# A change to a kernel

A Trainium2 kernel in raw Bass. Each change is traced through the code before it is run; then its result is given, and at the end why.

## The inputs

From the reference program:

~~~python
kernel_name = 'mk_xattn_ffn_d4_seqx_r8_a664a6'
~~~

The reference program's inputs, by name, type and shape:

~~~text
x: float32 [8, 128, 128]
ctx_1024: float32 [8, 128, 128]
mask_Bx1xSxS2_bk0: bool [8, 1, 128, 128]
L0_xattn_Wq: float32 [128, 128]
L0_xattn_Wk: float32 [128, 128]
L0_xattn_Wv: float32 [128, 128]
L0_xattn_Wo: float32 [128, 128]
L0_ffn_Ws: float32 [128, 8]
L0_ffn_bs: float32 [8]
L0_ffn_W1: float32 [8, 128, 512]
L0_ffn_b1: float32 [8, 512]
L0_ffn_W2: float32 [8, 512, 128]
L0_ffn_b2: float32 [8, 128]
L1_xattn_W_q: float32 [128, 128]
L1_xattn_W_k: float32 [128, 128]
L1_xattn_W_v: float32 [128, 128]
L1_xattn_W_proj: float32 [128, 128]
L1_xattn_b_proj: float32 [128]
L1_ffn_w_gate: float32 [384, 128]
L1_ffn_w_up: float32 [384, 128]
L1_ffn_w_down: float32 [128, 384]
L2_xattn_Wq: float32 [128, 128]
L2_xattn_bq: float32 [128]
L2_xattn_Wkv: float32 [128, 256]
L2_xattn_bkv: float32 [256]
L2_xattn_Wo: float32 [128, 128]
L2_xattn_bo: float32 [128]
L2_ffn_centroids: float32 [8, 128]
L2_ffn_ln_g: float32 [8, 128]
L2_ffn_ln_b: float32 [8, 128]
L2_ffn_W1: float32 [8, 128, 512]
L2_ffn_b1: float32 [8, 512]
L2_ffn_W2: float32 [8, 512, 128]
L2_ffn_b2: float32 [8, 128]
L3_xattn_Wq: float32 [16, 128, 8]
L3_xattn_bq: float32 [16, 8]
L3_xattn_Wk: float32 [16, 128, 8]
L3_xattn_bk: float32 [16, 8]
L3_xattn_Wv: float32 [16, 128, 8]
L3_xattn_bv: float32 [16, 8]
L3_xattn_Wo: float32 [128, 128]
L3_xattn_bo: float32 [128]
L3_ffn_routers: float32 [4, 128, 16]
L3_ffn_W1: float32 [16, 128, 512]
L3_ffn_W2: float32 [16, 512, 128]
~~~

## The kernel

This version passes the check below. Parts that the changes do not touch are left out, as marked.

~~~python
import concourse.bass as bass
from concourse import mybir
from contextlib import ExitStack
F32 = mybir.dt.float32
BF16 = mybir.dt.bfloat16
I32 = mybir.dt.int32
U32 = mybir.dt.uint32
U8 = mybir.dt.uint8
ALU = mybir.AluOpType
ACT = mybir.ActivationFunctionType
AX = mybir.AxisListType
P = 128
B = 8
D = 128
H, DH = 16, 8
ROWS = 16
# ... lines 17 to 20 left out
F = 512
FC = F // P
QF = 384
QC = QF // P
E8, E16 = 8, 16
# ... lines 26 to 33 left out
ORDER = [g for n in range(GS) for g in (n, GS + 2 * n, GS + 2 * n + 1)]
ORDER8 = ORDER[0:3 * (E8 * SB // P)] + list(range(GS + 2 * (E8 * SB // P), NG))
CAP = 128
RW = 2 * P + 4
PAD_ID = B * P
OLD = [B, NG, NG, NG]
FIRST = NG - 3
NT = 4
# ... lines 42 to 45 left out
EPS = 1e-5
MAGIC = 1.5 * 2.0 ** 23
OWN = 4096.0
QMAX = 32767.0
# ... lines 50 to 65 left out
        self.layer, self.kind, self.E, self.nb = layer, kind, E, nb
        self.before, self.par = before, par
        self.logits, self.exps, self.route = logits, exps, route
# ... lines 69 to 72 left out
M0 = Mix(0, "gelu", E8, B, 0, (0, 0), 0, 0, None)
# ... lines 74 to 78 left out
EARLY = 3
TIE = -(2.0 ** -25)
def build(nc, a, out):
    ctx = ExitStack()
    with ctx:
        def sb(name, shape, dt=F32):
            return ctx.enter_context(nc.sbuf_tensor(name, shape, dt))
        sems = {}
        def S(name):
            if name not in sems:
                sems[name] = ctx.enter_context(nc.semaphore(name))
            return sems[name]
# ... lines 91 to 93 left out
        xn = sb("xn", [P, B, D])
# ... lines 95 to 100 left out
        rs = sb("rs", [P, H])
# ... lines 102 to 108 left out
        probs = scr[:, 4096:5120].rearrange("p (b e k) -> p b e k", b=B, e=E8)
# ... lines 110 to 129 left out
        ident = sb("ident", [P, P])
# ... lines 131 to 137 left out
        ind = sb("ind", [P, 2, 2, HC * P], BF16)
        half = sb("half", [P, B])
# ... lines 140 to 147 stand in the diff
        wraw = big[:, 2 * E8 * F:2 * E8 * F + 1280].rearrange("p (n d) -> p n d", n=10)
        wqr = big[:, 2 * E8 * F + 1280:2 * E8 * F + 2432].rearrange("p (n k) -> p n k", n=3)
# ... lines 150 to 158 left out
        b8 = sb("b8", [E8, F])
# ... lines 160 to 162 left out
        bs8 = sb("bs8", [P, E8])
        lg = sb("lg", [P, NG * E16])
        lt = sb("lt", [P, NG * E16])
        ohb = sb("ohb", [P, (NG + 1) * E16], BF16)
        r1 = sb("r1", [P, NG])
# ... lines 168 to 171 left out
        before = sb("before", [P, E16 + 1])
# ... lines 173 to 193 left out
        wrest = sb("wrest", [P, NG])
# ... lines 195 to 213 left out
        xn2 = scr[:, 2048:3072].rearrange("p (b d) -> p b d", b=B)
# ... lines 215 to 245 left out
        xn_d = nc.dram_tensor("xn_d", (B * P + P, D), F32, kind="Internal").ap()
        ya_d = nc.dram_tensor("ya_d", (B * P + NG * P, D), F32, kind="Internal").ap()
        yb_d = nc.dram_tensor("yb_d", (B * P + NG * P, D), F32, kind="Internal").ap()
        xr_d = nc.dram_tensor("xr_d", (B * P + P, RW), F32, kind="Internal").ap()
# ... lines 250 to 258 left out
        wrc = sb("wrc", [P, 36])
        am = sb("am", [P, 7])
# ... lines 261 to 266 stand in the diff
        psum = ctx.enter_context(nc.psum_tensor("psum", [P, 8, 512], F32))
        bank = [psum[:, n, :] for n in range(8)]
# ... lines 269 to 280 left out
        def pool_rstd(pool, link, n, i):
            t = slice(PARTS[n][i].start, PARTS[n][i].stop)
            pool.wait_ge(S("var_ready"), part(n, i))
            if n == XL[1]:
                link(pool, pool.tensor_tensor(rstd[:, t], mv[:, t, 1], eps1[:, t], ALU.add))
# ... lines 286 to 300 stand in the diff
            for i in tiles:
                if i == KB and L in OB:
# ... lines 303 to 317 left out
        def act_attention(act, L):
            n0 = B * L
            def copies(dst, src_sem, done, row, which):
                for n in which:
                    h, c = n // 2, n % 2
                    act.wait_ge(S(src_sem), 4 * L + n + 1)
                    act.activation(dst[:, c, 4 * h:4 * h + 4, :].rearrange("p b k -> p (b k)"), bank[4 + n],
                                   ACT.Identity, bias=bcol[:, row, c:c + 1]).then_inc(S(done), 1)
# ... lines 326 to 331 left out
            def copy_oU(i):
# ... lines 333 to 335 left out
                act.activation(oU[:, :], bank[6], ACT.Copy).then_inc(S("oU_copied"), 1)
            def copy_oT(i):
                act.wait_ge(S("oT_ps"), n0 + i + 1)
                act.activation(oT[:, :], outs(i)[:, 0:P], ACT.Copy).then_inc(S("oT_copied"), 1)
            copies(KT, "k_ps", "k_copied", 4 + L, range(4))
            for n in range(2):
                act.wait_ge(S("xnT_ps"), 2 * XT[L] + n + 1)
                act.activation(xnT[:, 512 * n:512 * n + 512], bank[6 * n], ACT.Copy).then_inc(S("xnT_copied"), 1)
# ... lines 344 to 358 left out
        def tile_stats(dve, tiles, src):
            for b in tiles:
                last = dve.bn_stats(stats[:, b, :], src[:, b, :])
            return last
        def part_variance(dve, link, n, i, last):
            link(dve, last)
            for b in PARTS[n][i]:
                last = dve.bn_aggr(mv[:, b, :], stats[:, b, :])
            last.then_inc(S("var_ready"), 1)
        def normalise_tiles(dve, n, i, src, dst, tiles):
            dve.wait_ge(S("rstd_ready"), part(n, i))
            for b in tiles:
                dve.tensor_scalar(dst[:, b, :], src[:, b, :], mv[:, b, 0:1], rstd[:, b:b + 1],
                                  ALU.subtract, ALU.mult).then_inc(S("xn_ready"), 1)
# ... lines 373 to 378 left out
        def dve_values(dve, L):
            if L > 0:
                dve.wait_ge(S("ld_bo"), 16 * 5)
            for n in range(2):
                dve.wait_ge(S("v_ps"), 2 * L + n + 1)
                src = bank[2 + n].rearrange("p (b h d) -> p b h d", b=4, h=H)
                dst = Va[:, 4 * n:4 * n + 4, :, 0:DH]
                if L in VB:
                    for b in range(4):
                        last = dve.tensor_tensor(dst[:, b], src[:, b],
                                                 bv[:, VB[L], :].rearrange("p (h d) -> p h d", h=H), ALU.add)
                else:
                    last = dve.tensor_copy(dst, src)
            last.then_inc(S("v_copied"), 1)
        def dve_attention(dve, link, L):
# ... lines 394 to 416 left out
            def residual(i):
# ... lines 418 to 421 left out
                dve.tensor_tensor(xi, xi, outs(i)[:, P:2 * P], ALU.add).then_inc(S("x_res"), 1)
            def centre_router():
                E = ROUTERS[L].shape[-1]
# ... lines 425 to 443 left out
            if L == 0:
# ... lines 445 to 450 stand in the diff
                        link(dve, dve.tensor_reduce(unmasked[:, :].unsqueeze(2), fill[:, :, :], AX.X, ALU.max))
                    dve.tensor_tensor(fill[:, :, :], fill[:, :, :], unmasked[:, :].unsqueeze(2).to_broadcast([P, B, P]),
                                      ALU.subtract).then_inc(S("fill_ready"), 1)
# ... lines 454 to 458 left out
                if i >= B:
                    dve.wait_ge(S("x_res"), n0 + i - 2)
                    last = tile_stats(dve, [i - 3], x)
# ... lines 462 to 476 left out
                if 2 < i < B:
                    dve.wait_ge(S("x_res"), n0 + i - 2)
                    last = tile_stats(dve, [i - 3], x)
# ... lines 480 to 487 left out
            dve.wait_ge(S("x_res"), n0 + B)
            part_variance(dve, link, n, 1, tile_stats(dve, [B - 1], x))
            if L not in CHOICE:
# ... lines 491 to 497 stand in the diff
                pe.matmul(bank[b], identb[:, :], spareb, start=True, stop=True)
# ... lines 499 to 509 left out
        def pe_attention(pe, L):
# ... lines 511 to 518 left out
            if L == 3:
                pe.wait_ge(S("y_ready"), M0.nb + M1.nb)
                pe.wait_ge(S("hT_copied"), M0.nb + M1.nb)
# ... lines 522 to 700 left out
            def sum_router():
                pe.wait_ge(S("consts"), 3)
                pe.wait_ge(*{0: (S("ld_b0"), 64), 2: (S("late_copied"), 2), 3: (S("ld_rw16"), 16)}[L])
                E = ROUTERS[L].shape[-1]
                pe.matmul(bank[4][:, 256:256 + E], ones[:, :], ROUTERS[L], start=True, stop=True
                          ).then_inc(S("xT_ps"), 1)
            def logits(k):
                E = ROUTERS[L].shape[-1]
# ... lines 709 to 810 left out
        def dve_blocks(dve, link, m, hots, chosen):
# ... lines 812 to 822 left out
            def hidden(j):
                e = expert(dve, m, j)
                dve.wait_ge(S("h_ps"), n0 + j + 1)
                bias = b1r[:, bass.ds(e, 1), :].rearrange("p a f -> p (a f)")
                if due(n0 + j):
                    dve.wait_ge(S("h_ready"), n0 + j)
                dve.tensor_tensor(hb[:, :], bank[1], bias, ALU.add).then_inc(S("hb_ready"), 1)
            def outputs(j, p):
                e = expert(dve, m, j)
                bias = b2r[:, e, :]
# ... lines 833 to 838 left out
                dve.tensor_tensor(ys[:, p, :], bank[3][:, 0:D], bias, ALU.add).then_inc(S("y_ready"), 1)
# ... lines 840 to 856 left out
        def pe_prefix(pe, E, own_marked=False):
# ... lines 858 to 869 left out
        def dve_softmax(dve, link, k, E, bias):
            v = lambda t: t[:, 0:B * E].rearrange("p (b e) -> p b e", b=B)
            dve.wait_ge(S("logits"), k.logits + 1)
            dve.wait_ge(S("rstd_ready"), part(XL[0] + 1, 1))
            link(dve, dve.tensor_tensor(v(lg), v(bank[4]), rstd[:, :].unsqueeze(2).to_broadcast([P, B, E]), ALU.mult))
            link(dve, dve.tensor_tensor(v(lg), v(lg), bias.unsqueeze(1).to_broadcast([P, B, E]), ALU.add))
            link(dve, dve.tensor_reduce(r1[:, 0:B].unsqueeze(2), v(lg), AX.X, ALU.max))
            dve.tensor_tensor(v(lg), v(lg), r1[:, 0:B].unsqueeze(2).to_broadcast([P, B, E]), ALU.subtract
                              ).then_inc(S("logits_shifted"), 1)
# ... lines 879 to 893 stand in the diff
            pe.wait_ge(S("fill_ready"), 2)
            pe.wait_ge(S("late_copied"), 2)
# ... lines 896 to 921 left out
            for e in range(3):
                pick(e)
                if e > 0:
# ... lines 925 to 932 stand in the diff
            link(dve, dve.memset(lowf[:, 0:1], 0.0))
# ... lines 934 to 939 stand in the diff
            dve.wait_ge(S("probsT"), 1)
# ... lines 941 to 972 left out
            dve.memset(psum[:, 6:8, :], 0.0).then_inc(S("sums_clear"), 1)
# ... lines 974 to 1004 left out
            dve.wait_ge(S("combined"), M0.nb)
# ... lines 1006 to 1010 left out
        def pool_choice(pool, link):
# ... lines 1012 to 1018 left out
            link(pool, pool.tensor_scalar(eps1[:, :], unmasked[:, :], -2.0 ** 20, EPS, ALU.mult, ALU.add))
            link(pool, pool.iota(toki, [[1, B * P]], 0, 0))
            pool.tensor_copy(tokf, toki).then_inc(S("tokens_numbered"), 1)
            pool.tensor_copy(same.rearrange("p (e k) -> p e k", e=HC), hmask[:, :].unsqueeze(2).to_broadcast([P, HC, ROWS])
                             ).then_inc(S("tokens_numbered"), 1)
# ... lines 1024 to 1030 stand in the diff
            link(pool, pool.tensor_copy(tv[:, :, :, 3], prest))
            link(pool, pool.tensor_tensor(prest, prest, tv[:, :, :, 3], ALU.subtract))
            pool.tensor_copy(tv[:, :, :, 4], prest).then_inc(S("tokens_numbered"), 1)
            pool.wait_ge(S("xn_stored"), 16)
# ... lines 1035 to 1049 left out
        def pe_later_weights(pe):
            pe.wait_ge(S("ld_wt"), 64)
            for n in range(4):
                ins = pe.transpose(bank[2][:, P * n:P * n + P], wraw[:, 6 + n, :], ident[:, :])
            ins.then_inc(S("late_ps"), 1)
            pe.wait_ge(S("ld_e8w"), 48)
# ... lines 1056 to 1061 stand in the diff
                    ins = pe.transpose(bank[[0, 1, 5][n]][:, P * t:P * t + P], wqr[:, n, P * t:P * t + P], ident[:, :])
                ins.then_inc(S("late_ps"), 1)
        def act_later_weights(act):
            act.wait_ge(S("late_ps"), 1)
            for n, dst in enumerate((wq[:, 1, :, 0:DH], wk[:, 1, :, 0:DH])):
                act.activation(dst, bank[2][:, P * n:P * n + P].rearrange("p (h d) -> p h d", h=H), ACT.Copy)
            act.activation(wv[:, 1, :], bank[2][:, 2 * P:3 * P], ACT.Copy)
            act.activation(wo[:, 1, :], bank[2][:, 3 * P:4 * P], ACT.Copy).then_inc(S("late_copied"), 1)
# ... lines 1070 to 1072 left out
            act.activation(rw[:, 1, :], bank[3][:, 2 * E8:3 * E8], ACT.Copy).then_inc(S("late_copied"), 1)
            for n in range(3):
                act.wait_ge(S("late_ps"), n + 3)
                act.activation(wqT[:, n, :], bank[[0, 1, 5][n]][:, 0:QF], ACT.Copy).then_inc(S("late_copied"), 1)
        def act_keep(act):
            act.wait_ge(S("late_ps"), 6)
            act.activation(keepT[:, :, :], psum[:, 2:4, :].rearrange("p a (b q) -> p (a b) q", b=4), ACT.Copy, scale=-1.0 / FILL, bias=1.0).then_inc(S("late_copied"), 1)
        def scale_of(k):
            return qs[:, k, :] if k < 3 else qo[:, k - 3, :]
        def dve_scale(dve, link, k, unit=None):
# ... lines 1083 to 1087 left out
            by = 1.0 / QMAX if unit is None else am[:, 4:5]
# ... lines 1089 to 1096 left out
        def pe_scale(pe, k):
            pe.wait_ge(S("row_max"), k + 1)
            pe.matmul(bank[7][:, 0:P], am[:, 6:7].to_broadcast([P, P]), ident[:, :], start=True, stop=True
                      ).then_inc(S("max_all_ps"), 1)
        def dve_quantised(dve, link):
            dve.memset(magic, MAGIC)
            dve.memset(unmagic, -MAGIC)
            dve.wait_ge(S("xn_ready"), 32)
            dve.tensor_reduce(am[:, 6:7], xn[:, :, :].rearrange("p b d -> p (b d)"), AX.X, ALU.max,
                              apply_absolute_value=True).then_inc(S("row_max"), 1)
# ... lines 1107 to 1110 left out
            dve.tensor_scalar(h0, h0, MAGIC, None, ALU.subtract).then_inc(S("xnT_copied"), 1)
            dve.wait_ge(S("act_scaled"), 1)
            dve.tensor_scalar(h1, h1, MAGIC, None, ALU.subtract).then_inc(S("xnT_copied"), 1)
            def row_max_products(which):
                for n in range(6):
                    dve.wait_ge(S("gu_ps"), 6 * which + n + 1)
                    c, k, h = GU[n] if which == 0 else GU[n // 2 + 3 * (n % 2)]
                    last = dve.tensor_reduce(rs[:, n:n + 1], bank[k], AX.X, ALU.max, apply_absolute_value=True)
                link(dve, last)
# ... lines 1120 to 1152 stand in the diff
                link(dve, dve.tensor_scalar(v, v, qw[:, 1:2], MAGIC, ALU.mult, ALU.add))
                dve.tensor_scalar(v, v, MAGIC, None, ALU.subtract).then_inc(S("o_whole"), 1)
# ... lines 1155 to 1160 left out
        def act_quantised(act):
            act.activation(spare[:, :], half[:, 0:1], ACT.Sigmoid)
            act.wait_ge(S("xnT_ps"), 6)
            act.wait_ge(S("q_scale"), 1)
            act.activation(xnT[:, 512:1024], bank[1], ACT.Identity, scale=scale_of(0)[:, 1:2], bias=magic
                           ).then_inc(S("act_scaled"), 1)
            act.wait_ge(S("gu_ps"), 6)
# ... lines 1168 to 1190 stand in the diff
            act.wait_ge(S("b1_folded_ps"), 2)
            act.activation(nb1[:, 0:FC, :], b1p, ACT.Copy, scale=-1.0)
            act.wait_ge(S("b1z_clear"), 1)
# ... lines 1194 to 1205 stand in the diff
        def pool_quantised(pool):
            pool.memset(hT[:, :], 0.0).then_inc(S("b1z_clear"), 1)
            pool.memset(hs[:, :], 0.0).then_inc(S("b1z_clear"), 1)
# ... lines 1209 to 1229 stand in the diff
                    ins = pe.matmul(bank[6][:, E8 * c:E8 * c + E8], b1rows[:, P * c:P * c + P], ident[0:E8, 0:E8],
                                    start=True, stop=True)
                ins.then_inc(S("b1_folded_ps"), 1)
            def fold_b2(experts):
                y = bank[6][0:E8, P:P + D]
                for e in experts:
# ... lines 1236 to 1260 left out
            for c in range(QC):
                if c == 0:
                    pe.wait_ge(S("gate_taken"), 1)
                else:
                    pe.wait_ge(S("gate2_taken"), c)
# ... lines 1266 to 1275 stand in the diff
            unread(pe, 5, 3)
            pe_scale(pe, 4)
            fold_b2(range(E8 - 2, E8))
            for c, n in ((0, 0), (0, 1), (1, 0), (2, 0), (1, 1), (2, 1)):
# ... lines 1280 to 1283 left out
                else:
                    pe.wait_ge(S("act_scaled"), 4)
# ... lines 1286 to 1355 left out
        def act_routed(act):
            def normalise_again(i):
                act.wait_ge(S("norm2_ready"), i + 1)
                for b in PARTS[XL[2] + 1][i]:
                    act.activation(xn2[:, b, :], x[:, b, :], ACT.Identity, scale=s2[:, b:b + 1], bias=m2[:, b:b + 1]
                                   ).then_inc(S("xn2_ready"), 1)
            normalise_again(0)
            for n in range(2):
                act.wait_ge(S("ohT_ps"), n + 1)
                act.activation(ohT[:, 512 * n:512 * n + 512], bank[6 + n][0:E8, :], ACT.Copy).then_inc(S("ohT_copied"), 1)
            normalise_again(1)
            for n, dst in enumerate((hs, hT)):
                act.wait_ge(S("bias_ps"), n + 1)
                act.activation(dst[:, :], bank[6 + n], ACT.Copy).then_inc(S("bias_copied"), 1)
            act.wait_ge(S("ld_e2"), 16 * (1 + FC))
            def hidden(g):
# ... lines 1372 to 1375 left out
                act.activation(hsg[:, g % 2, :], bank[1 + g % 2], ACT.Copy).then_inc(S("h_ready"), 1)
            def outputs(g):
                act.wait_ge(S("y_ps"), chain_group(-1, g) + 1)
                act.activation(ysg[:, g, :], bank[[5, 7][g % 2]][:, 0:D], ACT.Copy).then_inc(S("y_ready"), 1)
            act_steps(act, -1, hidden, outputs)
# ... lines 1381 to 1386 stand in the diff
            if li == 0:
                act.wait_ge(S("ld_e3"), 16 * (1 + FC))
# ... lines 1389 to 1394 left out
            def outputs(g):
# ... lines 1396 to 1398 left out
                act.activation(rows[:, g, 0:D], bank[[5, 7][g % 2]][:, 0:D], ACT.Copy,
                               scale=wslot[:, ORDER[g]:ORDER[g] + 1]).then_inc(S("y_ready"), 1)
            act_steps(act, li, hidden, outputs if li < NT - 1 else None)
        def pool_routed(pool):
            k = M1
            pool.wait_ge(S("group1_ready"), k.route + 1)
            pool.tensor_tensor(tokg[:, :, :, :], group1[:, :, :].unsqueeze(2).to_broadcast([P, B, 2, NG]),
# ... lines 1406 to 1412 stand in the diff
                    pool.wait_ge(S("xsT_ps"), chain_group(-1, g - 3) + 1)
                pool.indirect_dma_start(xsg[:, g % XG, :], None, xn_d[0:B * P + P, :],
# ... lines 1415 to 1423 left out
            def plus(n):
                xv, xnv = (t[:, 4 * (n % 2):4 * (n % 2) + 4, :].rearrange("p b d -> p (b d)") for t in (x, xn))
                if n < 2:
                    pool.wait_ge(S("xn_ready"), 6 * B)
# ... lines 1428 to 1438 left out
        def pool_layer(pool, link, li):
            k = LAY[li + 1]
            nt = OLD[li]
            pool.wait_ge(S("group1_ready"), k.route + 1)
            pool.tensor_tensor(fromg[:, 0:nt, 0, :], groupn[:, 0:nt, :],
                               offs[:, min(li, 1), 0:nt].unsqueeze(2).to_broadcast([P, nt, NG]), ALU.mult
# ... lines 1445 to 1451 stand in the diff
                q = ORDER[g]
# ... lines 1453 to 1466 left out
            last = li == NT - 1
# ... lines 1468 to 1506 left out
        def dve_experts_of_blocks(dve, link, E):
# ... lines 1508 to 1511 left out
            link(dve, dve.tensor_reduce(bef[:, :].unsqueeze(2), j, AX.X, ALU.add))
            dve.tensor_scalar(be[:, :], bef[:, :], float(E - 1), None, ALU.min).then_inc(S("block_experts"), 1)
        def dve_stage(dve, li, d):
            k = LAY[li + 1]
            if d == 0:
                dve.wait_ge(S("block_experts"), k.route + 1)
# ... lines 1518 to 1524 stand in the diff
                ins = dve.tensor_copy((W1d if li < 0 else W1x)[d % len(W1d)][:, F * u:F * u + F], W1[k.layer][:, bass.ds(e * F, F)])
# ... lines 1526 to 1528 left out
        def dve_routed(dve, link):
            k = M1
            E = E8
# ... lines 1532 to 1538 left out
            dve.tensor_tensor(v(ohb), v(lg), wide(r1), ALU.is_equal).then_inc(S("onehot"), 1)
# ... lines 1540 to 1596 left out
        def dve_choose(dve, link, li, part, tiles):
# ... lines 1598 to 1601 left out
            dve.wait_ge(S("logits"), logits_due(li, part))
# ... lines 1603 to 1605 left out
            if li == 0:
                dve.wait_ge(S("rstd_ready"), sum(len(n) for n in PARTS))
# ... lines 1608 to 1615 left out
        def dve_layer(dve, link, li):
            k = LAY[li + 1]
            nt = OLD[li]
            E = E16
# ... lines 1620 to 1640 left out
            if li == 0:
                last = dve_choose(dve, link, li, 0, range(B))
            else:
# ... lines 1644 to 1646 left out
                last = dve_choose(dve, link, li, 1, range(FIRST, NG))
            last.then_inc(S("onehot"), 1)
            dve.sem_inc(S("logits_shifted"), 1)
# ... lines 1650 to 1656 stand in the diff
                                        group[:, 0:nt].unsqueeze(2).to_broadcast([P, nt, NG]), ALU.is_equal))
            dve.tensor_scalar(fromg[:, 0:nt, 1, :], groupn[:, 0:nt, :], row[:, 0:1], None, ALU.mult
                              ).then_inc(S("group1_ready"), 1)
            for h in range(2):
# ... lines 1661 to 1666 stand in the diff
                                  AX.X, ALU.add).then_inc(S("rowi_ready"), 1)
            dve_experts_of_blocks(dve, link, E)
            link(dve, dve.reciprocal(wtop[:, 0:nt], wrest[:, 0:nt]))
            link(dve, dve.tensor_copy(w3[:, 0:nt, 0], wtop[:, 0:nt]))
            link(dve, dve.tensor_tensor(wrest[:, 0:nt], wtop[:, 0:nt], w3[:, 0:nt, 0], ALU.subtract))
            link(dve, dve.tensor_copy(w3[:, 0:nt, 1], wrest[:, 0:nt]))
            link(dve, dve.tensor_tensor(wrest[:, 0:nt], wrest[:, 0:nt], w3[:, 0:nt, 1], ALU.subtract))
            dve.tensor_copy(w3[:, 0:nt, 2], wrest[:, 0:nt]).then_inc(S("w3_ready"), 1)
# ... lines 1675 to 1737 left out
        def pe_tokens(pe, li, g, buffer):
            pe.wait_ge(S(f"rows_in{g % XG}"), rows_in(li, g))
            pe.wait_ge(S("xsT_copied"), chain_group(li, g))
            pe.transpose(bank[0][:, 0:P], buffer, ident[:, :]).then_inc(S("xsT_ps"), 1)
        def pe_routed(pe):
# ... lines 1743 to 1751 left out
            def biases(n):
                pe.wait_ge(S("ohT_copied"), n + 1)
                for b in HALVES[n]:
# ... lines 1755 to 1761 stand in the diff
                pe.matmul(bank[4][:, 256:256 + NG], identb[:, :], blank[:, n, :], start=n == 0, stop=False)
            for b in range(B):
# ... lines 1764 to 1780 left out
        def pe_layer(pe, li):
            k = LAY[li + 1]
            nt = OLD[li]
            E = E16
            def turn_rows(g):
                n = chain_group(li, g)
                pe.wait_ge(S("y_ready"), n + 1)
                pe.transpose(bank[[5, 7][g % 2]][:, P:2 * P], rows[:, g, 0:D], ident[:, :]).then_inc(S("yT_ps"), 1)
# ... lines 1789 to 1863 left out
        def _(sp):
# ... lines 1865 to 1883 left out
            sp.dma_start(bs8[:, :], row(a[k + "bs"]).to_broadcast([P, E8])).then_inc(S("ld_b0"), 16)
# ... lines 1885 to 1901 left out
            sp.dma_start(b8[:, :], a["L2_ffn_b1"]).then_inc(S("ld_b2"), 16)
# ... lines 1903 to 1912 left out
            sp.wait_ge(S("consts"), 2)
            sp.dma_start(xn_d[B * P:B * P + P, :], hT[:, 0:D]).then_inc(S("spare_cleared"), 16)
            sp.wait_ge(S("consts"), 3)
            for t, n in ((xr_d, B), (y0_d, NG), (y1_d, NG)):
                sp.dma_start(t[n * P:n * P + P, :], padrow[:, :]).then_inc(S("spare_cleared"), 16)
            with nc.allow_non_contiguous_dma(reason="the numbers beside each row"):
                sp.dma_start(xr_d[0:B * P, 2 * D:RW].rearrange("(b p) c -> p b c", p=P), ids[:, :, :]).then_inc(S("spare_cleared"), 16)
            sp.wait_ge(S("xn_ready"), 2 * B)
            sp.dma_start(xn_d[0:B * P, :].rearrange("(b p) d -> p b d", p=P), xn[:, :, :]).then_inc(S("xn_stored"), 16)
            sp.wait_ge(S("w_pad"), len(PAD))
            sp.wait_ge(S("late_ps"), 5)
            load_experts(sp, 2)
# ... lines 1925 to 1940 stand in the diff
        @block.gpsimd
        def _(pool):
# ... lines 1943 to 1971 left out
            pool.tensor_copy(identb[:, :], ident[:, :]).then_inc(S("consts"), 1)
            pool.memset(ones[:, :], 1.0)
            pool.memset(onesb[:, :], 1.0)
            pool.memset(hT[:, :], 0.0).then_inc(S("consts"), 1)
# ... lines 1976 to 2000 left out
            pool.tensor_scalar(tiles[:, :], iot[:, 0:B], float(P), OWN - P * (B + GS), ALU.mult, ALU.add
                               ).then_inc(S("consts"), 1)
            for L in range(4):
# ... lines 2004 to 2006 left out
                if L > 0:
                    for i in range(2):
                        pool_rstd(pool, link, XL[L], i)
                    pool.wait_ge(S("xn_ready"), XR[L] + B)
                pool_attention(pool, L, range(first, B))
                if L == 0:
                    pool.wait_ge(S("ld_mask"), 16)
# ... lines 2014 to 2022 stand in the diff
                    pool_choice(pool, link)
# ... lines 2024 to 2032 left out
        def _(act):
# ... lines 2034 to 2036 left out
            for n in range(2):
                act.wait_ge(S("ctx_ps"), n + 1)
                act.activation(ctxT[:, 512 * n:512 * n + 512], bank[n], ACT.Copy).then_inc(S("ctx_copied"), 1)
# ... lines 2040 to 2105 left out
XL = [0, 2, 4, 6]
HALVES = [range(0, 4), range(4, 8)]
ENDED = [range(0, 6), range(6, 8)]
PARTS = [[range(B)], ENDED, HALVES, ENDED, HALVES, ENDED, HALVES, ENDED]
def part(n, i):
    return sum(len(PARTS[m]) for m in range(n)) + i + 1
# ... lines 2112 to 2128 left out
~~~

## The check

Each version is built for the chip and then run in the instruction-level simulator with its race detector on. The run must end, and the outputs must be finite and agree with the reference within bounds. A version can fail by a data race, a semaphore race, a deadlock, NaN or inf, wrong values, a read of memory that it has not written, or a refusal by the build. The simulator fills memory that was never written with NaN and refuses most reads of bytes that still belong to an earlier tile.

## Change 1, to the kernel above

~~~diff
--- before.py
+++ after.py
@@ -140,8 +140,8 @@
         spare = sb("spare", [P, 1])
         stats = sb("stats", [P, B, 6])
         mv = sb("mv", [P, B, 2])
-        rstd = sb("rstd", [P, B])
-        s2 = sb("s2", [P, B])
+        rstds = sb("rstds", [P, 2, B])
+        rstd, s2 = rstds[:, 0, :], rstds[:, 1, :]
         m2 = sb("m2", [P, B])
         rwc = sb("rwc", [P, 3, E16])
         big = sb("big", [P, 4 * E8 * F])
@@ -261,6 +261,7 @@
         qs = sb("qs", [P, 4, 2])
         qo = sb("qo", [P, 3, 2])
         QG, QU, QV = (scr[:, QC * B * P * n:QC * B * P * (n + 1)].rearrange("p (c t) -> p c t", c=QC) for n in range(3))
+        QGi, QUi, QVi = (t.bitcast(I32) for t in (QG, QU, QV))
         PAIRS = [slice(2 * c, 2 * c + 2) for c in range(QC)]
         GU = [(0, 0, 0), (1, 2, 0), (2, 4, 0), (0, 1, 1), (1, 3, 1), (2, 5, 1)]
         magic, unmagic = wrc[:, 0:1], wrc[:, 1:2]
@@ -286,15 +287,18 @@
             else:
                 link(pool, pool.tensor_scalar(rstd[:, t], mv[:, t, 1], EPS, None, ALU.add))
             pool.tensor_tensor(rstd[:, t], rstd[:, t], half[:, t], ALU.pow).then_inc(S("rstd_ready"), 1)
-        def pool_second_norm(pool, link, n, i):
+        def pool_two_norms(pool, link, n, i):
             t = slice(PARTS[n][i].start, PARTS[n][i].stop)
+            pool.wait_ge(S("var_ready"), part(n, i))
+            pool.tensor_scalar(rstd[:, t], mv[:, t, 1], EPS, None, ALU.add)
+            link(pool, pool.tensor_scalar(s2[:, t], mv[:, t, 1], 1.0 + EPS, EPS * EPS, ALU.mult, ALU.add))
+            pool.tensor_tensor(rstds[:, :, t], rstds[:, :, t],
+                               half[:, t].unsqueeze(1).to_broadcast([P, 2, t.stop - t.start]), ALU.pow
+                               ).then_inc(S("rstd_ready"), 1)
             pool.wait_ge(S("rstd_ready"), part(n, i))
-            link(pool, pool.tensor_tensor(s2[:, t], rstd[:, t], rstd[:, t], ALU.mult))
-            link(pool, pool.tensor_tensor(s2[:, t], s2[:, t], mv[:, t, 1], ALU.mult))
-            link(pool, pool.tensor_scalar(s2[:, t], s2[:, t], EPS, None, ALU.add))
-            link(pool, pool.tensor_tensor(s2[:, t], s2[:, t], half[:, t], ALU.pow))
-            link(pool, pool.tensor_tensor(s2[:, t], s2[:, t], rstd[:, t], ALU.mult))
-            link(pool, pool.tensor_tensor(m2[:, t], s2[:, t], mv[:, t, 0], ALU.mult))
+            pool_shift(pool, link, s2, t)
+        def pool_shift(pool, link, by, t):
+            link(pool, pool.tensor_tensor(m2[:, t], mv[:, t, 0], by[:, t], ALU.mult))
             pool.tensor_scalar(m2[:, t], m2[:, t], -1.0, None, ALU.mult).then_inc(S("norm2_ready"), 1)
         def pool_attention(pool, L, tiles):
             n0 = B * L
@@ -445,6 +449,8 @@
                 zeros(1, 0)
             maxima(1, 0)
             for i in range(B + 2):
+                if L == 0 and i == B - 3:
+                    dve_digits(dve, link)
                 if L == 0 and i == B - 1:
                     dve.wait_ge(S("fill_ready"), 1)
                     with nc.allow_low_precision(reason="a maximum of two values that 16 bits hold"):
@@ -491,7 +497,8 @@
                 normalise_tiles(dve, n, 1, x, xn, PARTS[n][1])
         def normalise_rest(dve, L):
             n = XL[L] + 1
-            normalise_tiles(dve, n, 0, x, xn, range(EARLY, 6))
+            if L < 3:
+                normalise_tiles(dve, n, 0, x, xn, range(EARLY, 6))
             normalise_tiles(dve, n, 1, x, xn, PARTS[n][1])
         def unread(pe, b, n):
             for _ in range(n):
@@ -879,15 +886,18 @@
             dve.wait_ge(S("logits_exp"), k.exps + 1)
             link(dve, dve.tensor_reduce(r1[:, 0:B].unsqueeze(2), v(lt), AX.X, ALU.add))
             link(dve, dve.reciprocal(r1[:, 0:B], r1[:, 0:B]))
-            r1w = r1[:, 0:B].unsqueeze(2).to_broadcast([P, B, E]).unsqueeze(3).to_broadcast([P, B, E, ROWS])
-            return dve.tensor_tensor(probs, v(lt).unsqueeze(3).to_broadcast([P, B, E, ROWS]), r1w, ALU.mult)
+            for b in HALVES:
+                t, n = slice(b.start, b.stop), len(b)
+                r1w = r1[:, t].unsqueeze(2).to_broadcast([P, n, E]).unsqueeze(3).to_broadcast([P, n, E, ROWS])
+                dve.tensor_tensor(probs[:, t], v(lt)[:, t].unsqueeze(3).to_broadcast([P, n, E, ROWS]), r1w, ALU.mult
+                                  ).then_inc(S("probs"), 1)
         def act_softmax(act, k, E):
             act.wait_ge(S("logits_shifted"), k.exps + 1)
             act.activation(lt[:, 0:B * E], lg[:, 0:B * E], ACT.Exp).then_inc(S("logits_exp"), 1)
         def pe_choice(pe):
             pe_later_weights(pe)
-            pe.wait_ge(S("probs"), 1)
             for b in range(B):
+                pe.wait_ge(S("probs"), b // 4 + 1)
                 ins = pe.transpose(bank[6 + b // 4][:, P * (b % 4):P * (b % 4) + P],
                                    probs[:, b, :, :].rearrange("p e k -> p (e k)"), ident[:, :])
             ins.then_inc(S("probsT"), 1)
@@ -925,8 +935,8 @@
                     unread(pe, 3, 4 * e)
             pe.wait_ge(S("sums_clear"), 1)
             pe_blocks(pe, M0, pick)
-        def dve_choice(dve, link):
-            dve_softmax(dve, link, M0, E8, bs8[:, :]).then_inc(S("probs"), 1)
+        def dve_digits(dve, link):
+            dve.wait_ge(S("consts"), 3)
             for r, bit in enumerate(BITS):
                 dve.tensor_scalar(kv[:, r:r + 1], iotp[:, :], ROWS - 1 if r + 1 < len(BITS) else 3, bit,
                                   ALU.bitwise_and, ALU.logical_shift_left)
@@ -934,6 +944,8 @@
             for r in range(WHOLE):
                 last = dve.tensor_scalar(kvm[:, r:r + 1], kv[:, r + 1:r + 2], -2.0 ** BITS[r], None, ALU.add)
             link(dve, last)
+        def dve_choice(dve, link):
+            dve_softmax(dve, link, M0, E8, bs8[:, :])
             normalise_rest(dve, 0)
             rows = psum[:, 6:8, :].rearrange("p a n -> p (a n)")
             digit = lambda r: bank[4 + r % 2][:, 400 + r:401 + r]
@@ -1024,7 +1036,7 @@
             pool.tensor_scalar(tv[:, :, :, 0], blank[:, 0, 0:B].unsqueeze(1).to_broadcast([P, E8, B]), float(B * P), None,
                                ALU.subtract)
             pool.tensor_copy(tv[:, :, :, 1], row[:, 0:1].unsqueeze(2).to_broadcast([P, E8, B]))
-            pool.wait_ge(S("probs"), 1)
+            pool.wait_ge(S("probs"), 2)
             p = prob1.rearrange("p b e -> p e b")
             link(pool, pool.tensor_copy(tv[:, :, :, 2], p))
             link(pool, pool.tensor_tensor(prest, p, tv[:, :, :, 2], ALU.subtract))
@@ -1056,6 +1068,7 @@
             for n in range(3):
                 ins = pe.transpose(bank[3][:, E8 * n:E8 * n + E8], e8w[:, n, :], ident[0:E8, 0:E8])
             ins.then_inc(S("late_ps"), 1)
+            unread(pe, 5, 8)
             pe.wait_ge(S("wq4"), 1)
             for n in range(3):
                 for t in range(QC):
@@ -1120,33 +1133,37 @@
                 dve.tensor_reduce(am[:, 6:7], rs[:, 0:6], AX.X, ALU.max).then_inc(S("row_max"), 1)
             row_max_products(0)
             qg = dve_scale(dve, link, 1, qx[:, 0:1])
-            dve.tensor_scalar(QG[:, 0, :].rearrange("p (h n) -> p h n", h=2), psum[:, PAIRS[0], :], qg[:, 1:2], MAGIC,
-                              ALU.mult, ALU.add).then_inc(S("gate_taken"), 1)
-            dve.wait_ge(S("gate_taken"), 1)
-            dve.tensor_scalar(QG[:, 0, :], QG[:, 0, :], MAGIC, None, ALU.subtract).then_inc(S("gate_taken"), 1)
+            dve.tensor_scalar(QGi[:, 0, :].rearrange("p (h n) -> p h n", h=2), psum[:, PAIRS[0], :], qg[:, 1:2], None,
+                              ALU.mult).then_inc(S("gate_taken"), 1)
+            def marked(c):
+                dve.wait_ge(S("gate_taken"), 1)
+                dve.wait_ge(S("sigmoid_whole"), c + 1)
+                return dve.scalar_tensor_tensor(QV[:, c, :], QVi[:, c, :], 65535.0, QGi[:, c, :], ALU.min, ALU.mult)
+            def largest(c):
+                return dve.tensor_reduce(rs[:, c:c + 1], QV[:, c, :], AX.X, ALU.max, apply_absolute_value=True)
+            def largest_of_all():
+                dve.tensor_reduce(am[:, 6:7], rs[:, 0:QC], AX.X, ALU.max).then_inc(S("row_max"), 1)
             row_max_products(1)
+            marked(0)
             qu = dve_scale(dve, link, 2, qx[:, 0:1])
-            for c in range(QC):
-                v = QV[:, c, :]
-                dve.wait_ge(S("gate_scaled"), c + 1)
-                link(dve, dve.scalar_tensor_tensor(v, v, 65535.0, QG[:, c, :], ALU.min, ALU.mult))
-                last = dve.tensor_reduce(rs[:, c:c + 1], v, AX.X, ALU.max, apply_absolute_value=True)
+            largest(0)
+            for c in range(1, QC):
+                link(dve, marked(c))
+                last = largest(c)
             link(dve, last)
-            dve.tensor_reduce(am[:, 6:7], rs[:, 0:QC], AX.X, ALU.max).then_inc(S("row_max"), 1)
+            largest_of_all()
             link(dve, dve.tensor_scalar(rs[:, 8:9], qg[:, 0:1], 2.0 ** -16, None, ALU.mult))
             qv = dve_scale(dve, link, 3, rs[:, 8:9])
             for c in range(QC):
-                v = QV[:, c, :]
                 if c == 0:
-                    link(dve, dve.tensor_scalar(v, v, qv[:, 1:2], MAGIC, ALU.mult, ALU.add))
+                    link(dve, dve.tensor_scalar(QVi[:, c, :], QV[:, c, :], qv[:, 1:2], None, ALU.mult))
                 else:
                     dve.wait_ge(S("act_scaled"), c + 1)
-                dve.wait_ge(S("up_whole"), c + 1)
-                ins = dve.scalar_tensor_tensor(v, v, MAGIC, QU[:, c, :], ALU.subtract, ALU.mult)
-                link(dve, ins)
-                last = dve.tensor_reduce(rs[:, c:c + 1], v, AX.X, ALU.max, apply_absolute_value=True)
+                dve.wait_ge(S("up_taken"), c + 1)
+                link(dve, dve.tensor_tensor(QV[:, c, :], QVi[:, c, :], QUi[:, c, :], ALU.mult))
+                last = largest(c)
             link(dve, last)
-            dve.tensor_reduce(am[:, 6:7], rs[:, 0:QC], AX.X, ALU.max).then_inc(S("row_max"), 1)
+            largest_of_all()
             link(dve, dve.tensor_tensor(rs[:, 9:10], qv[:, 0:1], qu[:, 0:1], ALU.mult))
             qw = dve_scale(dve, link, 4, rs[:, 9:10])
             for v in (QV[:, 0, 0:512], QV[:, 0, 512:1024], QV[:, 1, :]):
@@ -1168,23 +1185,20 @@
             act.wait_ge(S("q_scale"), 2)
             qg = scale_of(1)
             for c in range(1, QC):
-                act.activation(QG[:, c, :].rearrange("p (h n) -> p h n", h=2), psum[:, PAIRS[c], :], ACT.Identity,
-                               scale=qg[:, 1:2], bias=magic).then_inc(S("gate2_taken"), 1)
+                act.activation(QGi[:, c, :].rearrange("p (h n) -> p h n", h=2), psum[:, PAIRS[c], :], ACT.Copy,
+                               scale=qg[:, 1:2]).then_inc(S("gate2_taken"), 1)
             for c in range(QC):
                 if c == 0:
-                    act.wait_ge(S("gate_taken"), 2)
+                    act.wait_ge(S("gate_taken"), 1)
                 else:
-                    act.wait_ge(S("gate_whole"), c)
-                act.activation(QV[:, c, :], QG[:, c, :], ACT.Sigmoid, scale=qg[:, 0:1]).then_inc(S("act_step"), 1)
-                act.wait_ge(S("act_step"), 2 * c + 1)
-                act.activation(QV[:, c, :], QV[:, c, :], ACT.Identity, scale=65536.0, bias=magic
-                               ).then_inc(S("act_step"), 1)
-                act.wait_ge(S("act_step"), 2 * c + 2)
-                act.activation(QV[:, c, :], QV[:, c, :], ACT.Relu, bias=unmagic).then_inc(S("gate_scaled"), 1)
+                    act.wait_ge(S("gate2_taken"), c)
+                act.activation(QV[:, c, :], QGi[:, c, :], ACT.Sigmoid, scale=qg[:, 0:1]).then_inc(S("act_step"), 1)
+                act.wait_ge(S("act_step"), c + 1)
+                act.activation(QVi[:, c, :], QV[:, c, :], ACT.Copy, scale=65536.0).then_inc(S("sigmoid_whole"), 1)
             act.wait_ge(S("q_scale"), 3)
             for c in range(QC):
-                act.activation(QU[:, c, :].rearrange("p (h n) -> p h n", h=2), psum[:, PAIRS[c], :], ACT.Identity,
-                               scale=scale_of(2)[:, 1:2], bias=magic).then_inc(S("up_taken"), 1)
+                act.activation(QUi[:, c, :].rearrange("p (h n) -> p h n", h=2), psum[:, PAIRS[c], :], ACT.Copy,
+                               scale=scale_of(2)[:, 1:2]).then_inc(S("up_taken"), 1)
             b1p = bank[6][:, 0:FC * E8].rearrange("p (c e) -> p c e", c=FC)
             act.wait_ge(S("b1_folded_ps"), 1)
             act.activation(b1rows, bank[6][0:E8, :], ACT.Copy).then_inc(S("b1_copied"), 1)
@@ -1194,12 +1208,11 @@
             act.activation(b1z[:, :, :, E8 - 1], b1p, ACT.Copy).then_inc(S("b1_copied"), 1)
             act.wait_ge(S("q_scale"), 4)
             for c in range(1, QC):
-                act.activation(QV[:, c, :], QV[:, c, :], ACT.Identity, scale=scale_of(3)[:, 1:2], bias=magic
-                               ).then_inc(S("act_scaled"), 1)
+                act.activation(QVi[:, c, :], QV[:, c, :], ACT.Copy, scale=scale_of(3)[:, 1:2]).then_inc(S("act_scaled"), 1)
             act.wait_ge(S("q_scale"), 5)
             act.activation(QV[:, 2, :], QV[:, 2, :], ACT.Identity, scale=scale_of(4)[:, 1:2], bias=magic
                            ).then_inc(S("act_step"), 1)
-            act.wait_ge(S("act_step"), 2 * QC + 1)
+            act.wait_ge(S("act_step"), QC + 1)
             act.activation(QV[:, 2, :], QV[:, 2, :], ACT.Identity, bias=unmagic).then_inc(S("act_scaled"), 1)
             act.wait_ge(S("b2_folded_ps"), 1)
             act.activation(b2p[:, :], bank[6][0:E8, P:P + D], ACT.Copy).then_inc(S("b2_folded"), 1)
@@ -1209,21 +1222,17 @@
             pool.wait_ge(S("b1z_clear"), 2)
             pool.tensor_copy(lnz[:, :, E8 - 1], lnT[:, 1, :]).then_inc(S("b1z_clear"), 1)
             pool.tensor_copy(lanesx[:, :, :], lanes[:, :].unsqueeze(2).to_broadcast([P, P, NG]))
-            for c in range(1, QC):
-                pool.wait_ge(S("gate2_taken"), c)
-                pool.tensor_scalar(QG[:, c, :], QG[:, c, :], MAGIC, None, ALU.subtract).then_inc(S("gate_whole"), 1)
-            for c in range(QC):
-                pool.wait_ge(S("up_taken"), c + 1)
-                pool.tensor_scalar(QU[:, c, :], QU[:, c, :], MAGIC, None, ALU.subtract).then_inc(S("up_whole"), 1)
         def pe_quantised(pe):
-            def fold_b1_rows():
+            def fold_b1_rows(experts):
                 y = bank[6][0:E8, :]
-                pe.matmul(y, ident[0:E8, 0:E8], b8[:, :], start=True, stop=False)
-                pe.wait_ge(S("b1z_clear"), 3)
-                for e in range(E8):
+                for e in experts:
+                    if e == 0:
+                        pe.matmul(y, ident[0:E8, 0:E8], b8[:, :], start=True, stop=False)
+                        pe.wait_ge(S("b1z_clear"), 3)
                     ins = pe.matmul(y, lnz[:, e, E8 - 1 - e:2 * E8 - 1 - e], W1[2][:, F * e:F * e + F],
                                     start=False, stop=e == E8 - 1)
-                ins.then_inc(S("b1_folded_ps"), 1)
+                    if e == E8 - 1:
+                        ins.then_inc(S("b1_folded_ps"), 1)
             def turn_b1():
                 pe.wait_ge(S("b1_copied"), 1)
                 for c in range(FC):
@@ -1266,10 +1275,10 @@
                 product(1, c)
                 product(1, c + 3)
             pe_scale(pe, 2)
-            fold_b1_rows()
+            fold_b1_rows(range(E8 - 2))
             pe_scale(pe, 3)
             pe.wait_ge(S("up_taken"), QC)
-            unread(pe, 5, 4)
+            fold_b1_rows(range(E8 - 2, E8))
             turn_b1()
             unread(pe, 5, 4)
             fold_b2(range(E8 - 2))
@@ -1381,6 +1390,11 @@
         def act_layer(act, li):
             k = LAY[li + 1]
             nt = OLD[li]
+            if li == 0:
+                act.wait_ge(S("norm2_ready"), len(ENDED) + 1)
+                for b in range(EARLY, 6):
+                    act.activation(xn[:, b, :], x[:, b, :], ACT.Identity, scale=rstd[:, b:b + 1], bias=m2[:, b:b + 1]
+                                   ).then_inc(S("xn2_ready"), 1)
             act.wait_ge(S("logits_shifted"), k.exps + 1)
             act.activation(lt[:, 0:nt * E16], lg[:, 0:nt * E16], ACT.Exp).then_inc(S("logits_exp"), 1)
             act.activation(spare[:, :], half[:, 0:1], ACT.Silu)
@@ -1406,7 +1420,7 @@
                                tok2[:, :, :].unsqueeze(3).to_broadcast([P, B, 2, NG]), ALU.mult
                                ).then_inc(S("tokg_ready"), 1)
             pool.wait_ge(S("rowi_ready"), k.route + 1)
-            pool.wait_ge(S("xn_stored"), 32)
+            pool.wait_ge(S("xn_stored"), 48)
             def gather(g):
                 q = ORDER8[g]
                 if g >= 3:
@@ -1445,7 +1459,7 @@
                                ).then_inc(S("tokg_ready"), 1)
             pool.wait_ge(S("rowi_ready"), k.route + 1)
             if li == 0:
-                pool.wait_ge(S("xn_stored"), 64)
+                pool.wait_ge(S("xn_stored"), 112)
             else:
                 pool.wait_ge(S("rows_stored"), 16 * NG * li)
             def gather(g):
@@ -1518,7 +1532,7 @@
             if d >= len(W1d):
                 dve.wait_ge(S("h_ps"), chain_group(li, at(li, (d - len(W1d)) // 2)) + 1)
             if li == 0 and d == 2:
-                dve.wait_ge(S("xn_stored"), 64)
+                dve.wait_ge(S("xn_stored"), 112)
             for u, e in enumerate(staged_experts(mybir.EngineType.DVE, li, d)):
                 if li < 0:
                     dve.tensor_copy(nbd[:, d // 2, :, 2 * (d % 2) + u:2 * (d % 2) + u + 1], nb1[:, :, bass.ds(e, 1)])
@@ -1650,7 +1664,6 @@
             if li == 0:
                 normalise_rest(dve, 3)
             dve.wait_ge(S("logits_exp"), k.exps + 1)
-            dve.tensor_reduce(wrest[:, 0:nt].unsqueeze(2), v(lt), AX.X, ALU.add)
             dve.wait_ge(S("counts"), k.route + 1)
             link(dve, dve_slots(dve, link, nt, E, bank[5], bank[5][:, nt * E:nt * E + E]))
             link(dve, dve.tensor_tensor(groupn[:, 0:nt, :], groups[:, :].unsqueeze(1).to_broadcast([P, nt, NG]),
@@ -1661,6 +1674,7 @@
                 t = slice(nt // 2 * h, nt // 2 * (h + 1))
                 dve.tensor_tensor(lanen[:, :, t], lanesx[:, :, t], lane[:, t].unsqueeze(1).to_broadcast([P, P, nt // 2]), ALU.is_equal
                                   ).then_inc(S("lane1_ready"), 1)
+            dve.tensor_reduce(wrest[:, 0:nt].unsqueeze(2), v(lt), AX.X, ALU.add)
             dve.wait_ge(S("tok_ps"), k.route + 1)
             with nc.allow_low_precision(reason="the sum of two whole numbers, written as a row's number"):
                 dve.tensor_reduce(rowi[:, :].unsqueeze(2), bank[4][:, 256:256 + 2 * NG].rearrange("p (n g) -> p g n", n=2),
@@ -1755,7 +1769,9 @@
                     ins = pe.matmul(bank[6 + n][:, P * (b % 4):P * (b % 4) + P], ohT[:, P * b:P * b + P], b2p[:, :],
                                     start=True, stop=True)
                 ins.then_inc(S("bias_ps"), 1)
+            unread(pe, 2, 4)
             biases(0)
+            unread(pe, 2, 4)
             pe.wait_ge(S("lane1_ready"), 1)
             pe.wait_ge(S("tokg_ready"), k.route + 1)
             for n in range(2):
@@ -1925,16 +1941,25 @@
             sp.wait_ge(S("y_ready"), M0.nb)
             sp.dma_start(W1[3].rearrange("p (e f) -> p e f", e=E16), a["L3_ffn_W1"].rearrange("e d f -> d e f")
                          ).then_inc(S("ld_e3"), 16)
-            sp.wait_ge(S("xn2_ready"), B)
-            sp.dma_start(xn_d[0:B * P, :].rearrange("(b p) d -> p b d", p=P), xn2).then_inc(S("xn_stored"), 16)
+            for t in ENDED:
+                sp.wait_ge(S("xn2_ready"), t.stop)
+                sp.dma_start(xn_d[P * t.start:P * t.stop, :].rearrange("(b p) d -> p b d", p=P), xn2[:, t.start:t.stop, :]
+                             ).then_inc(S("xn_stored"), 16)
             sp_combined(sp)
             for c in range(FC):
                 sp.dma_start(W2[3].rearrange("p (e c d) -> p e c d", e=E16, c=FC)[:, :, c, :],
                              a["L3_ffn_W2"][:, P * c:P * c + P, :].rearrange("e p d -> p e d")).then_inc(S("ld_e3"), 16)
-            sp.wait_ge(S("xn_ready"), 8 * B)
-            for n, t in enumerate((xn, x)):
-                sp.dma_start(xr_d[0:B * P, D * n:D * n + D].rearrange("(b p) d -> p b d", p=P), t[:, :, :]
-                             ).then_inc(S("xn_stored"), 16)
+            def store_rows(n, src, t):
+                sp.dma_start(xr_d[P * t.start:P * t.stop, D * n:D * n + D].rearrange("(b p) d -> p b d", p=P),
+                             src[:, t.start:t.stop, :]).then_inc(S("xn_stored"), 16)
+            for t in ENDED:
+                sp.wait_ge(S("x_res"), 3 * B + t.stop)
+                store_rows(1, x, t)
+            sp.wait_ge(S("xn_ready"), 7 * B + EARLY)
+            sp.wait_ge(S("xn2_ready"), B + 6 - EARLY)
+            store_rows(0, xn, ENDED[0])
+            sp.wait_ge(S("xn_ready"), 7 * B + EARLY + 2)
+            store_rows(0, xn, ENDED[1])
             for li in range(NT - 1):
                 sp_rows(sp, li)
             sp.wait_ge(S("rows_out"), 16 * (NG8 + NG))
@@ -2014,9 +2039,10 @@
                     pool.tensor_scalar(fill[:, :, :], mask8[:, :, :], 1.0, -FILL, ALU.subtract, ALU.mult
                                        ).then_inc(S("fill_ready"), 1)
                 for i in range(2):
-                    pool_rstd(pool, link, XL[L] + 1, i)
-                    if L == 2:
-                        pool_second_norm(pool, link, XL[L] + 1, i)
+                    (pool_two_norms if L == 2 else pool_rstd)(pool, link, XL[L] + 1, i)
+                    if L == 3 and i == 0:
+                        pool.wait_ge(S("rstd_ready"), part(XL[L] + 1, i))
+                        pool_shift(pool, link, rstd, slice(EARLY, 6))
                 if L == 0:
                     pool.wait_ge(S("ld_w"), 16 * (len(PAD) - 2))
                     pad(PAD[2:])
~~~

### Trace

1. Diff in order.
- `rstds` [P,2,B] holds `rstd` and `s2`; I32 views `QGi/QUi/QVi` alias `QG/QU/QV`.
- Pool: `pool_two_norms` and `pool_shift` (`rstd_ready`, `norm2_ready`, `m2`).
- DVE: `dve_digits` moves into layer 0 attention at i = 5; `normalise_rest(3)` drops tiles 3..5; `probs` is raised twice.
- PE: `unread(pe, 5, 8)`; later `unread(pe, 2, 4)` twice; `fold_b1_rows` split 6 + 2.
- Quantised block: magic adds become int32 writes; Pool's subtracts go, with `gate_whole`, `up_whole`, `gate_scaled`; `sigmoid_whole` is new; `act_step` is renumbered.
- ACT writes `xn` tiles 3..5 in `act_layer(0)`.
- DVE: the `wrest` reduction moves later.
- SP: stores split; `xn_stored` waits become 48 and 112.

2. Second norm algebra. Old: rstd·(rstd²·v + EPS)^-0.5 with rstd² = 1/(v+EPS). This equals (v + EPS·(v+EPS))^-0.5 = (v(1+EPS) + EPS²)^-0.5, which is what `1.0 + EPS, EPS * EPS, ALU.mult, ALU.add` followed by the pow gives. `half[:, t]` broadcasts to [P,2,6] or [P,2,2], matching `rstds[:, :, t]`.

3. Is the unlinked `rstd` add seen by the pow? The Trainium skill's GPSIMD page says cores are not held together between instructions, but each finishes its share in order, and an instruction completes only when all eight cores have. The `link` on the `s2` op therefore also implies the `rstd` add. The pow is followed by `pool.wait_ge(S("rstd_ready"), part(n, i))` before `pool_shift` reads `s2`.

4. `norm2_ready` counts: layer 2 gives 2 (`PARTS[5]` is ENDED), layer 3 gives one more, 3 = `len(ENDED) + 1`. For layer 3, `part(7,0)` = 13 + 1 = 14, awaited before `pool_shift(rstd, slice(3,6))`. Can `m2` be overwritten while ACT still reads it for `xn2`? Pool's `pool_routed` waits `xn_stored` 48, which needs SP's `xn2_ready` 8, so all eight ACT reads precede it.

5. ACT's new `xn` write. RAW on `x`: `norm2_ready` 3 follows `var_ready`, which follows DVE's statistics on residual tiles 0..5. WAR against PE transposing the previous `xn`: ACT itself waited `xnT_ps` in attention 3. DVE writes other tiles (0..2 earlier, 6..7 in `normalise_rest`). Scale and bias are [P,1] pointers, allowed for ACTIVATE. `xn2_ready` goes 9, 10, 11.

6. SP numbers. `xn_stored`: 16; two xn2 stores give 48; four row stores give 112. Both printed consumers, Pool and DVE's `d == 2`, use 112, and the routed gather uses 48: full totals, never a partial total of two DMAs in flight. Could a later store help the wait for 48? Layer 3 `x_res` of 30 needs layer 2's experts, hence that gather, so no. `xn_ready`: 56 + 3 = 59, then 61; SP waits 59 with `xn2_ready` 11, then 61. `x_res`: 24 + 6 and 24 + 8 cover the `x` tiles stored. SP's later waits do not hold the producers: DVE's `normalise_rest(3)` precedes `dve_stage`'s 112. No printed wait still asks 64 of `xn_ready`.

7. Softmax. The two halves cover tiles 0..3 and 4..7; PE waits `b // 4 + 1`, Pool waits 2. Operands are [P,4,8,16] on all sides. PE writes bank 6 while DVE computes the second half from `lt` and `r1`, both in SBUF, so no bank is shared.

8. `dve_digits`. It runs once, since i == B - 3 occurs once with L == 0. It reads `iotp` after `consts` 3 and ends with a `link`. The writer of `iotp` and the placement of `kv` are left out. Nothing printed rewrites them before the choice.

9. Gate path. DVE writes QGi[0], `gate_taken` 1; ACT writes QGi[1], QGi[2], `gate2_taken` 1, 2. Sigmoid c = 0 waits `gate_taken` 1, c = 1, 2 wait `gate2_taken` c. The int write waits `act_step` c+1 and raises `sigmoid_whole`. `marked(c)` waits `sigmoid_whole` c+1, which implies QGi[c] has been written. `marked(0)` reaches `largest(0)` across `dve_scale`, whose wait on a PE/DVE exchange and links lie between; its body is partly left out, but it is passed `link` and computes a chained scale. Deadlock? ACT's sigmoids precede its wait for `q_scale` 3, and row_max 3 is raised before `marked(0)`.

10. Numerics. Clamp and product: 65535·32767 = 2147385345, below 2^31; second product 32767² is smaller. DVE converts to fp32, so rounding matches the former fp32 products. Does an fp32-to-int32 write round to nearest as the magic add did? The Trainium skill does not say. Truncation would shift each quantised value by under one step of 32767, and nothing printed shows that it occurs. Sigmoid is non-negative, so dropping `Relu` loses nothing.

11. Up and value path. QUi raises `up_taken` 1..3; DVE waits c+1. QVi[0] is linked on DVE; QVi[1], [2] wait `act_scaled` 2, 3. In-place int and float views use identical addresses per element. `act_step` ends at 3 + 1 = `QC + 1`. PE's wait for `act_scaled` 4 still has its fourth increment. Pool's removed ops carried no wait that the remaining printed ops used: QG and QU now have ACT/DVE producers with direct waits.

12. `fold_b1_rows`: bank 6 starts at e = 0, stays open across `pe_scale(3)`, which writes bank 7, and stops at e = 7. The PSUM rule clears bits only in the written bank, so the partial sum survives. ACT reads it after `b1_folded_ps` 1, and ACT raises `up_taken` 3 before that wait, so PE's wait is met.

13. Dummy matmuls. Bank 5 is next overwritten by `wqr` transposes, and they run before that wait. Are attention readers of bank 5 finished? PE has by then computed layer 0 logits, which need all residuals; the exact waits are left out. In `pe_routed`, bank 2 is used by `hsg` only in later groups; ACT is on banks 6 and 7, DVE on bank 5. No printed reader meets either.

14. `wrest` move. It reads `lt` after `dve_slots`. Does that helper use `lt` as scratch? Its body is left out. The wait `logits_exp` stays in front of it, which would free `lg` for scratch; printed lines between do not write `lt`. The reciprocal follows linked ops in `dve_experts_of_blocks`, covering the reduction.

15. Weighing. No printed line gives a fault. The riskiest new access is ACT's write of `xn` tiles 3..5, closed by its own `xnT_ps` wait and by SP's `sp.wait_ge(S("xn2_ready"), B + 6 - EARLY)`. Residual risks are int32 rounding and scratch inside `dve_slots`, both giving wrong values if real. The forecast is a pass.

Verdict before the run: it passes the check (chance of passing: 77 in 100).

### Result

The version passed the check. It also gave the right result on a Trainium2 chip.

## Why change 1 passed

A near version failed with a data race:

~~~text
RaceCondition: Single-core race (core 0)
WRITE(lg) without proper synchronization with prior op READ(lg) which is Activation instruction #295, but this WRITE is only synchronized with Activation instructions through #291.
Prior Instruction I-1953 : ACT Activation wait:S[logits_shifted]>=2 out=[dt.float32@lt_set:[[192, 128], [1, 128]]] in=[dt.float32@lg_set:[[192, 128], [1, 128]], 0, 1, 0] func=ActivationFunctionType.Exp  update:S[logits_exp]++1
[cut]
~~~

From that version to this one:

~~~diff
--- before.py
+++ after.py
@@ -1664,4 +1664,5 @@
             if li == 0:
                 normalise_rest(dve, 3)
+            dve.wait_ge(S("logits_exp"), k.exps + 1)
             dve.wait_ge(S("counts"), k.route + 1)
             link(dve, dve_slots(dve, link, nt, E, bank[5], bank[5][:, nt * E:nt * E + E]))
@@ -1674,5 +1675,4 @@
                 dve.tensor_tensor(lanen[:, :, t], lanesx[:, :, t], lane[:, t].unsqueeze(1).to_broadcast([P, P, nt // 2]), ALU.is_equal
                                   ).then_inc(S("lane1_ready"), 1)
-            dve.wait_ge(S("logits_exp"), k.exps + 1)
             dve.tensor_reduce(wrest[:, 0:nt].unsqueeze(2), v(lt), AX.X, ALU.add)
             dve.wait_ge(S("tok_ps"), k.route + 1)
~~~

The place where it could most easily have broken is layer 0 of `dve_layer`. ACT's Exp, `act.activation(lt[:, 0:nt * E16], lg[:, 0:nt * E16], ACT.Exp)`, reads `lg`, and DVE later writes `lg` again.

The change moves the `wrest` reduction, which needs `lt`, below the lane comparisons. The wait `dve.wait_ge(S("logits_exp"), k.exps + 1)` stays above `dve_slots`. It therefore still holds DVE until the Exp has finished reading `lg`.

The near version moved that wait down together with the reduction. Its message names an unordered WRITE(lg) against the prior READ(lg) by I-1953, Activation #295, which waits `S[logits_shifted]>=2` and updates `S[logits_exp]`. The write was synchronized with Activation only through #291. The writing instruction is cut from the message. It is likely in `dve_slots`, whose body is not printed, because restoring the wait before that call is the only difference.

The rule comes from the message and the code: one wait served two hazards, the read of `lt` after its write and the write of `lg` after its read, and only the first moved with the reduction. The architecture page of the Trainium skill agrees that engines are ordered only by semaphores.

The version also gave the right result on a Trainium2 chip. Whether the near version harms a chip was not run.

The trace in hindsight. Step 14 decided it: it noted that the `logits_exp` wait stays in front of `dve_slots` and "would free `lg` for scratch", which is the protection the near version lost. It put its open question on `lt`, though, and step 15 ranked ACT's write of `xn` as riskiest instead.



Steps 4, 8, 9, 13 and 14 rested partly on left-out lines: Pool's call order, the writer of `iotp`, `dve_scale`, attention's waits and the body of `dve_slots`. The pass settles that `dve_slots` does not spoil `lt` at these inputs, and that the int32 writes of step 10 stay within bounds in the simulator and on the chip. It does not measure their rounding.

To carry over. When a read is moved later past other work on its engine, list every hazard its semaphore wait covers: a wait for another engine's output can also protect that engine's input from being overwritten, and must then stay ahead of the overwriting instruction, unless something else ahead of that instruction already covers the other engine's read.
